# A change to a kernel

A Trainium2 kernel in raw Bass. Each change is traced through the code before it is run; then its result is given, and at the end why.

## The inputs

The reference program's inputs, by name, type and shape:

~~~text
x: float32 [6250, 160]
src: int32 [100000]
dst: int32 [100000]
edge_attr_10: float32 [100000, 10]
edge_attr_12: float32 [100000, 12]
edge_attr_3: float32 [100000, 3]
edge_attr_4: float32 [100000, 4]
edge_attr_64: float32 [100000, 64]
edge_attr_8: float32 [100000, 8]
node_vec1: float32 [6250, 1]
node_vec1_n2: float32 [6250, 1]
node_vec1_n3: float32 [6250, 1]
L0_gnn_W_sc0: float32 [64, 64]
L0_gnn_W_sc1: float32 [32, 32]
L0_gnn_W_l1_0: float32 [64, 64]
L0_gnn_W_l1_1: float32 [32, 32]
L0_gnn_W_fc1: float32 [12, 100]
L0_gnn_W_fc2: float32 [100, 192]
L0_gnn_W_l2_0: float32 [96, 64]
L0_gnn_W_l2_1: float32 [96, 32]
L1_gnn_Ws_sc_a: float32 [64, 64]
L1_gnn_Wv_sc_a: float32 [32, 32]
L1_gnn_Ws_sc_c: float32 [64, 64]
L1_gnn_Wv_sc_c: float32 [32, 32]
L1_gnn_Ws_l1_a: float32 [64, 64]
L1_gnn_Wv_l1_a: float32 [32, 32]
L1_gnn_Ws_l1_c: float32 [64, 64]
L1_gnn_Wv_l1_c: float32 [32, 32]
L1_gnn_W_fc1: float32 [10, 100]
L1_gnn_W_fc2: float32 [100, 192]
L1_gnn_Ws_l2_a: float32 [96, 96]
L1_gnn_Wv_l2_a: float32 [96, 96]
L1_gnn_Ws_l2_c: float32 [96, 96]
L1_gnn_Wv_l2_c: float32 [96, 96]
L1_gnn_Ws_l3: float32 [96, 64]
L1_gnn_Wv_l3: float32 [96, 32]
L2_gnn_W_skip0: float32 [64, 96]
L2_gnn_W_skip1: float32 [32, 32]
L2_gnn_W_nl0: float32 [64, 64]
L2_gnn_W_nl1: float32 [32, 32]
L2_gnn_W_fc1: float32 [64, 64]
L2_gnn_W_fc2: float32 [64, 224]
L2_gnn_W_out_s: float32 [96, 96]
L2_gnn_W_out_v: float32 [128, 32]
L3_gnn_sc_w0: float32 [64, 64]
L3_gnn_sc_w1: float32 [32, 32]
L3_gnn_lin1_w0: float32 [64, 64]
L3_gnn_lin1_w1: float32 [32, 32]
L3_gnn_fc_w1: float32 [8, 64]
L3_gnn_fc_w2: float32 [64, 192]
L3_gnn_lin2_w0: float32 [96, 64]
L3_gnn_lin2_w1: float32 [96, 32]
L3_gnn_lin3_w: float32 [96, 1]
~~~

## The kernel

This version passes the check below. Parts that the changes do not touch are left out, as marked.

~~~python
from contextlib import ExitStack
import numpy as np
import concourse.bass as bass
from concourse import mybir
F32 = mybir.dt.float32
I32 = mybir.dt.int32
BF16 = mybir.dt.bfloat16
U16 = mybir.dt.uint16
ALU = mybir.AluOpType
ACT = mybir.ActivationFunctionType
N = 6250
E = 100000
D = 160
BN = 123
NB = 51
NPAD = BN * NB
LAST = N - (NB - 1) * BN
EC = 782
EPAD = 128 * EC
NOKEY = NPAD - 1
G = 4
GE = 128 * G
NG = 252
ROWS = EPAD + GE
RA, RB = 36, 72
CHA, CHB = 34, 16
NCHA = EC // CHA
SB0, SB1 = 102, 144
SBU = (1, 1, 1, 1)
NT0 = 49
SLOOP = NT0 * sum(SBU)
assert SB0 + 2 * SLOOP + 2 * SB1 == EC and EC % CHA == 0
BLK, LAG = 4, 10
ND, KT = 13, 3
NBK = -(-NB // BLK)
def chunks(c0, n):
    return [(c, min(CHB, c0 + n - c)) for c in range(c0, c0 + n, CHB)]
BCH = [chunks(0, SB0), chunks(SB0 + SLOOP, SB1), chunks(SB0 + 2 * SLOOP + SB1, SB1)]
BL0 = [SB0, SB0 + SLOOP + SB1]
MAGIC = 12582912.0
C_S, C_X = float(np.sin(np.pi / 8)), float(np.cos(np.pi / 8))
R3 = float(np.sqrt(3.0))
LAYERS = [
    dict(t="A", kf=12, c0=0, hid=100, wn=192, vb=96, ch=128, nch=3, scale=float(1 / np.sqrt(12.0)), fn=ACT.Silu),
    dict(t="A", kf=10, c0=12, hid=100, wn=192, vb=96, ch=128, nch=3, scale=1.0, fn=ACT.Silu),
    dict(t="B", kf=64, c0=0, hid=64, wn=224, vb=128, ch=120, nch=4, scale=1.0, fn=ACT.Relu),
    dict(t="A", kf=8, c0=22, hid=64, wn=192, vb=96, ch=128, nch=3, scale=float(1 / np.sqrt(8.0)), fn=ACT.Silu),
]
YC, SRCC, LOCC = 30, 34, 35
SHC, DSTC, LOCB, POSC = 64, 69, 70, 71
_INS = [
# ... lines 52 to 60 left out
def program(nc, A, out):
    ctx = ExitStack()
    with ctx:
        def sb(name, shape, dt=F32):
            return ctx.enter_context(nc.sbuf_tensor(name, shape, dt))
        def sem(name):
            return ctx.enter_context(nc.semaphore(name))
        TA = nc.dram_tensor("TA", (ROWS, RA), F32).ap()
        TB = nc.dram_tensor("TB", (ROWS, RB), F32).ap()
        PB = nc.dram_tensor("PB", (EPAD, RB - 64), F32).ap()
        HT = nc.dram_tensor("HT", (NPAD, D), F32).ap()
        SC = nc.dram_tensor("SC", (NPAD, 192), F32).ap()
        X = sb("X", [BN, NB, D])
        ACC = sb("ACC", [128, NB * 4 * BN])
        WK = sb("WK", [128, 11736])
        NP = WK[:, 8704:11736]
        PS = ctx.enter_context(nc.psum_tensor("PS", [128, 4096], F32))
# ... lines 78 to 81 left out
        SA, SCC = sb("SA", [BN, NB]), sb("SCC", [BN, NB])
        STT = sb("STT", [BN, NB, 6])
        MV = sb("MV", [BN, NB, 2])
        VE, RS, NM = sb("VE", [BN, NB]), sb("RS", [BN, NB]), sb("NM", [BN, NB])
        ANG, KK, SN, CS = sb("ANG", [BN, NB]), sb("KK", [BN, NB]), sb("SN", [BN, NB]), sb("CS", [BN, NB])
        TI = [sb("TIA", [64, 256], I32), sb("TIB", [64, 256], I32)]
        BKO = [sb("BKOA", [128, 256]), sb("BKOB", [128, 256])]
        NIF = sb("NIF", [1, 1])
        NI = [sb("NIA", [1, 1], I32), sb("NIB", [1, 1], I32)]
        FLG = sb("FLG", [1, 1], I32)
        WS = [sb("WS0", [64, 128]), sb("WS1", [128, 128]), sb("WS2", [64, 160]), sb("WS3", [64, 128])]
        KV = [sb("KV0", [96, 192]), sb("KV1", [96, 2, 192]), sb("KV2", [96, 192]), sb("KV3", [96, 192])]
        F1 = [sb(f"F1_{l}", [p["kf"], p["hid"]]) for l, p in enumerate(LAYERS)]
        FB = [sb(f"FB{l}", [6 * p["kf"], p["hid"]], BF16) if l != 2 else None for l, p in enumerate(LAYERS)]
# ... lines 96 to 103 left out
        OS = [ACC[0:96, 24000 + o:24000 + o + n] for o, n in ((0, 64), (64, 128), (192, 96), (288, 64))]
        OV = [ACC[0:p, 24352 + o:24352 + o + n] for o, n, p in ((0, 32, 96), (32, 64, 96), (96, 32, 128), (128, 32, 96))]
        OS[1], OV[1] = (t.rearrange("p (a n) -> p a n", a=2) for t in (OS[1], OV[1]))
        WO = [sb(f"WO{l}", [p["ch"], p["nch"], (160, 320, 192, 160)[l]]) for l, p in enumerate(LAYERS)]
        L3W = sb("L3W", [96, 1])
        ZERO = sb("ZERO", [128, 1])
        RSC = sb("RSC", [128, 2])
        def wk(a, n, p=128):
            return WK[0:p, a:a + n]
# ... lines 113 to 118 left out
        PX = ACC[:, 0:EC * (RB - 64)].rearrange("p (c f) -> p c f", f=RB - 64)
# ... lines 120 to 125 left out
        LT, ONE = NP[:, 0:128], NP[:, 128:256]
        CNT, INC, OFF = (NP[:, 256 + i * NB:256 + (i + 1) * NB] for i in range(3))
        CF = NP[:, 410:411]
        GI, CMP, BASF = NP[:, 640:896], NP[0:NB, 896:1152], NP[:, 1152:1408]
        GRP, DD, DDB, NGF = NP[0:NB, 411:412], NP[0:NB, 412:413], NP[0:NB, 1408:1536], NP[0:1, 413:414]
        ICC = NP[0:NB, 414:415]
        at = 0
        def take(n, p=128):
            nonlocal at
            v = WK[0:p, at:at + n]
            at += n
            return v
        TT = [take(G * RB) for _ in range(4)]
        GB = [take(G * D).rearrange("p (t f) -> p t f", t=G) for _ in range(2)]
        ET = [take(GE) for _ in range(2)]
        HH = [take(GE) for _ in range(2)]
        OH = [take(G * BN).rearrange("p (t f) -> p t f", t=G) for _ in range(2)]
        MS = [take(G * 480) for _ in range(2)]
# ... lines 144 to 149 left out
        tx = take(G * 96).rearrange("p (t c f) -> p t c f", t=G, c=3)
        assert at <= 11736, at
        twf = tw.rearrange("p t c f -> p (t c f)")
        XS = [twf[:, i * 144:(i + 1) * 144].bitcast(BF16).rearrange("p (t f) -> p t f", t=G) for i in range(4)]
        XR = twf[:, 576:624].rearrange("p (t f) -> p t f", t=G)
        SL = [tx.rearrange("p t c f -> p (t c f)")[:, u * RB:(u + 2) * RB] for u in range(4)]
        stageM = [WK[:, 5464 + i * CHB * RB:5464 + (i + 1) * CHB * RB] for i in range(2)]
        h = [NP[0:BN, i * 160:(i + 1) * 160] for i in range(4)]
        hT = [NP[:, 640 + i * 384:1024 + i * 384].rearrange("p (a n) -> p a n", a=3) for i in range(2)]
        EV = [NP[0:BN, 1408 + i * 352:1760 + i * 352] for i in range(2)]
        SK = [NP[0:BN, 2112 + i * 192:2304 + i * 192] for i in range(2)]
        OUTB = WK[0:BN, 0:NB * D].rearrange("p (j d) -> p j d", j=NB)
        SB = 10
        SK3 = [WK[0:BN, NB * D + i * SB * D:NB * D + (i + 1) * SB * D].rearrange("p (j d) -> p j d", j=SB) for i in range(2)]
        OO = [WK[0:BN, 2432 + i * 192:2624 + i * 192] for i in range(2)]
        SG = [WK[0:BN, 2816 + i * 96:2912 + i * 96] for i in range(2)]
        FP = [WK[0:BN, 3008 + i * 160:3168 + i * 160] for i in range(2)]
        hz = [WK[0:BN, 3328 + i * 320:3648 + i * 320] for i in range(2)]
        RW = [NP[0:96, 1856 + i * 96:1952 + i * 96] for i in range(4)]
        RWT = [NP[0:96, 2368 + i * 96:2464 + i * 96] for i in range(4)]
        RW3s, RW3v = NP[0:96, 2880:2944], NP[0:96, 2944:2976]
        def bank(i, n=512, p=128):
            return PS[0:p, i * 512:i * 512 + n]
        psW = [PS[:, i * 1024:(i + 1) * 1024].rearrange("p (t f) -> p t f", t=G) for i in range(2)]
        psH, psT = bank(4), bank(5)
# ... lines 175 to 178 left out
        psC = [bank(4), bank(5)]
        nT, nR = [bank(4), bank(5)], [bank(6), bank(7)]
        s_key, s_x, s_ld, s_w, s_ws, s_sh = (sem(n) for n in ("s_key", "s_x", "s_ld", "s_w", "s_ws", "s_sh"))
        s_g, s_gm = sem("s_g"), sem("s_gm")
        s_d, s_a, s_p = sem("s_d"), sem("s_a"), sem("s_p")
        s_zf = sem("s_zf")
        s_cn, s_cp, s_pos, s_bk = sem("s_cn"), sem("s_cp"), sem("s_pos"), sem("s_bk")
        s_sq, s_sqd, s_shd = sem("s_sq"), sem("s_sqd"), sem("s_shd")
        s_fl, s_gc, s_gi, s_gd, s_gq, s_rk = (sem(n) for n in ("s_fl", "s_gc", "s_gi", "s_gd", "s_gq", "s_rk"))
        s_nx, s_tb, s_free, s_tab = sem("s_nx"), sem("s_tb"), sem("s_free"), sem("s_tab")
        s_stg, s_prep = [sem("s_stg0"), sem("s_stg1")], sem("s_prep")
        s_ra, s_rb = [sem("s_ra0"), sem("s_ra1")], [sem("s_rb0"), sem("s_rb1")]
        s_bl, s_bs = ([sem(f"{n}{i}") for i in range(4)] for n in ("s_bl", "s_bs"))
        s_px = sem("s_px")
        s_ve, s_sd, s_st = sem("s_ve"), sem("s_sd"), sem("s_st")
        s_h, s_tp, s_ht, s_po, s_ev, s_xn = (sem(n) for n in ("s_h", "s_tp", "s_ht", "s_po", "s_ev", "s_xn"))
        s_hd = [[sem(f"s_hd{l}{i}") for i in range(2)] for l in range(4)]
        s_oo, s_xo, s_wz, s_wo, s_pa, s_ox, s_tl = (sem(n) for n in ("s_oo", "s_xo", "s_wz", "s_wo", "s_pa", "s_ox", "s_tl"))
        s_sk = [[sem(f"s_sk{l}{i}") for i in range(2)] for l in (2, 3)]
        s_o, s_sg, s_hz = sem("s_o"), sem("s_sg"), sem("s_hz")
        s_an, s_sn = sem("s_an"), sem("s_sn")
        s_az, s_le, s_out = sem("s_az"), sem("s_le"), sem("s_out")
        s_sep, s_xp = sem("s_sep"), sem("s_xp")
        s_rt, s_rc = sem("s_rt"), sem("s_rc")
        class Edge:
            def __init__(self, l):
                self.L = [sem(f"e{l}_L{i}") for i in range(4)]
                self.G = [sem(f"e{l}_G{i}") for i in range(2)]
                self.H = [sem(f"e{l}_H{i}") for i in range(2)] if l != 2 else None
                self.T, self.E, self.F1, self.S, self.F2, self.M, self.A, self.V, self.D, self.N = (
                    sem(f"e{l}_{n}") for n in ("T", "E", "F1", "S", "F2", "M", "A", "V", "D", "N"))
        EG = [Edge(l) for l in range(4)]
        block = ctx.enter_context(nc.Block())
        NKEYS = 2
        loads = []
        def kron(l, a, col, W):
            t = KV[l][:, a, :] if l == 1 else KV[l][:, :]
            for c in range(3):
                loads.append((t[32 * c:32 * c + 32, col + 32 * c:col + 32 * c + 32], W))
# ... lines 218 to 241 left out
        for l, p in enumerate(LAYERS):
            ns = 96 if l == 2 else 64
            for a in range(2 if l == 1 else 1):
# ... lines 245 to 248 left out
                for f0, m, col, nn, src in blocks:
                    for k in range(p["nch"]):
                        x0, x1 = max(f0, k * p["ch"]), min(f0 + m, (k + 1) * p["ch"])
                        if x0 < x1:
                            places.append((WO[l][x0 - k * p["ch"]:x1 - k * p["ch"], k, col:col + nn],
                                           src[x0 - f0:x1 - f0, :]))
        def ended(lo, t):
            j = t - 1 if lo == 2 else t
            return j // BLK if 0 <= j < NB and (j % BLK == BLK - 1 or j == NB - 1) else None
        for l in (0, 1, 3):
            nf = LAYERS[l]["kf"]
            for i, k in enumerate((0, 1, 2, 0, 1, 0)):
                places.append((FB[l][nf * i:nf * (i + 1), :], FP3[l][k]))
        def htile(l, j):
            return slice(j * BN, (j + 1) * BN)
        @block.sync
        def _(eng):
            eng.dma_start(keyA, A["keya"].rearrange("(p c) -> p c", p=128)).then_inc(s_key, 16)
            eng.dma_start(nxt, A["keyn"].rearrange("(p c) -> p c", p=128)).then_inc(s_nx, 16)
            eng.dma_start(keyB, A["keyb"].rearrange("(p c) -> p c", p=128)).then_inc(s_key, 16)
            eng.dma_start(X[:, :, :], A["x"].rearrange("(j p) d -> p j d", p=BN)).then_inc(s_x, 16)
            for t, n in ((Z1, "z1"), (Z2, "z2"), (Z3[:, :], "z3")):
                eng.dma_start(t, A[n]).then_inc(s_x, 16)
            eng.wait_ge(s_gm, 2)
            with nc.allow_non_contiguous_dma(reason="small strided weights"):
# ... lines 274 to 287 left out
            eng.wait_ge(s_tb, 1)
            eng.dma_start(PB.rearrange("(p c) f -> p (c f)", p=128), ACC[:, 0:EC * (RB - 64)]).then_inc(s_px, 16)
            eng.wait_ge(s_px, 16)
            ev = A["eb"].rearrange("(p c) f -> p c f", p=128)
            pv = PB.rearrange("(p c) f -> p c f", p=128)
            def rows_b(t, c, m, sm):
                st = t[:, 0:m * RB].rearrange("p (c f) -> p c f", f=RB)
                eng.dma_start(st[:, :, 0:64], ev[:, c:c + m, :] if isinstance(c, int) else ev[:, bass.ds(c, m), :])\
                   .then_inc(sm, 16)
                eng.dma_start(st[:, :, 64:RB], pv[:, c:c + m, :] if isinstance(c, int) else pv[:, bass.ds(c, m), :])\
                   .then_inc(sm, 16)
            for c, m in BCH[0]:
                eng.wait_ge(s_free, k - 1)
# ... lines 301 to 306 left out
            def put(j):
                eng.wait_ge(s_xo, NB * 3 + j + 1)
                r = BN if j < NB - 1 else LAST
                eng.dma_start(out[j * BN:j * BN + r, :], X[0:r, j, :]).then_inc(s_out, 16)
            for l, p in enumerate(LAYERS):
                e, b = EG[l], 0 if p["t"] == "A" else 1
                R, T = (RA, TA) if b == 0 else (RB, TB)
# ... lines 314 to 317 left out
                if l:
                    eng.wait_ge(s_le, l)
                eng.wait_ge(s_bk, NKEYS)
                n = eng.value_load(NI[b][0:1, 0:1], min_val=NT0 + 1, max_val=NG // 4 - 1)
                def load(i, u):
                    eng.wait_ge(e.M, i * 4 + (u + 1))
                    eng.wait_ge(e.N, i * 4 + (u + 1))
                    r = eng.value_load(TI[b][32:33, bass.ds(i * 4 + (u + 1), 1)], min_val=0, max_val=EPAD)
                    eng.dma_start(TT[u][:, 0:G * R], T[bass.ds(r, GE), :].rearrange("(p t) f -> p (t f)", t=G))\
                       .then_inc(e.L[u], 16)
                if l < 2:
                    def slot(i, u):
                        if not isinstance(i, int) or l:
                            eng.wait_ge(s_bs[u], i * (16 * SBU[u]) + 16 * SBU[u] * NT0 * l)
                            eng.sem_inc(s_sep, 1)
                        rows_b(SL[u], i * sum(SBU) + (BL0[l] + sum(SBU[:u])), SBU[u], s_bl[u])
                    for u in range(4):
                        load(0, u)
                    eng.wait_ge(s_xn, NB * (l + 1))
                    for i in range(2):
                        eng.wait_ge(s_hd[l][i], 16 * (NB - NB // 2 if i == 0 else NB // 2))
                    for u in range(4):
                        slot(0, u)
                    with eng.Fori(1, NT0) as i:
                        for u in range(4):
                            load(i, u)
                            if SBU[u]:
                                slot(i, u)
                with eng.Fori(NT0 if l < 2 else 0, n + 1) as i:
                    for u in range(4):
                        load(i, u)
                for u in range(4):
                    eng.wait_ge(e.L[u], n * 16 + 16)
                eng.sem_inc(s_sep, 1)
                if l < 2:
                    eng.wait_ge(s_le, l + 1)
                    for c, m in BCH[l + 1]:
                        eng.wait_ge(s_free, k - 1)
                        rows_b(stageM[k % 2], c, m, s_stg[k % 2])
                        k += 1
                if l == 2:
                    for j in range(NB):
                        eng.wait_ge(s_o if j >= 2 else s_le, j - 1 if j >= 2 else l + 1)
                        eng.dma_start(SK[j % 2], SC[htile(l, j), :]).then_inc(s_sk[0][j % 2], 16)
                if l == 3:
                    eng.sem_inc(s_tl, 1)
                    eng.wait_ge(s_le, 4)
                    for k in range(-(-NB // SB)):
                        if k >= 2:
                            for j in range((k - 2) * SB, (k - 1) * SB):
                                put(j)
                        m = min(SB, NB - k * SB)
                        eng.dma_start(SK3[k % 2][:, 0:m, :],
                                      SC[k * SB * BN:(k * SB + m) * BN, 0:160].rearrange("(j p) d -> p j d", p=BN))\
                           .then_inc(s_sk[1][k % 2], 16)
            for j in range((-(-NB // SB) - 2) * SB, NB):
                put(j)
            eng.wait_ge(s_out, 16 * NB)
        @block.gpsimd
        def _(eng):
# ... lines 378 to 403 left out
            def fill(st, sl):
                eng.tensor_copy(st[:, :, SRCC:SRCC + 1].bitcast(I32), keyB[:, sl].unsqueeze(2)).then_inc(s_prep, 1)
                eng.tensor_scalar(st[:, :, LOCC:LOCC + 1], keyA[:, sl].unsqueeze(2), 1.0, None, ALU.add).then_inc(s_prep, 1)
            def place(T, ps, st, sm):
                for q in range(st.shape[1]):
                    eng.indirect_dma_start(out=T[:, :], out_offset=bass.IndirectOffsetOnAxis(ap=ps(q), axis=0),
                                           in_=st[:, q, :], in_offset=None).then_inc(sm, 16)
            eng.wait_ge(s_key, 32)
            eng.wait_ge(s_fl, 1)
# ... lines 413 to 454 left out
            for l, p in enumerate(LAYERS):
                e, b = EG[l], 0 if p["t"] == "A" else 1
                R, vc = (RA, SRCC) if b == 0 else (RB, DSTC)
                if l == 0:
                    eng.wait_ge(s_bk, NKEYS)
                    eng.wait_ge(s_px, 16)
                    eng.memset(ACC[:, 0:NB * p["nch"] * BN], 0.0).then_inc(s_az, 1)
                elif l <= 2:
                    move(BCH[l], stageM)
                if l == 2:
                    for u in range(4):
                        eng.wait_ge(s_bs[u], 16 * SBU[u] * NT0 * 2)
                    eng.sem_inc(s_tab, 1)
                eng.wait_ge(s_bk, NKEYS)
                n = eng.value_load(NI[b][0:1, 0:1], min_val=NT0 + 1, max_val=NG // 4 - 1)
                m = 32 if l >= 2 else 16
                eng.wait_ge(s_hd[l][0], m * (NB - NB // 2))
                eng.wait_ge(s_hd[l][1], m * (NB // 2))
                def gather(i, u):
                    idx = TT[u][:, 0:G * R].rearrange("p (t f) -> p t f", t=G)
                    eng.wait_ge(e.L[u], i * 16 + 16)
                    eng.wait_ge(e.M, i * 4 + (u + 3))
                    eng.sem_inc(s_sep, 1)
                    for t in range(G):
                        eng.indirect_dma_start(
                            out=GB[u % 2][:, t, :], out_offset=None, in_=HT[:, :],
                            in_offset=bass.IndirectOffsetOnAxis(ap=idx[:, t, vc:vc + 1].bitcast(I32), axis=0))\
                           .then_inc(e.H[u % 2] if l != 2 and t == G - 1 else e.G[u % 2], 16)
                def scatter(i, u):
                    r = SBU[u]
                    st = SL[u][:, 0:r * RB].rearrange("p (c f) -> p c f", f=RB)
                    eng.wait_ge(s_bl[u], i * 32 + (32 * NT0 * l + 32))
                    eng.sem_inc(s_sep, 1)
                    place(TB, lambda q: st[:, q, POSC:POSC + 1].bitcast(I32), st, s_bs[u])
                def pause(i, u):
                    eng.wait_ge(e.G[u % 2], i * 96 + (u // 2 * 48 + 48))
                if l < 2:
                    with eng.Fori(0, NT0) as i:
                        for u in range(4):
                            scatter(i, u)
                            gather(i, u)
                            pause(i, u)
                with eng.Fori(NT0 if l < 2 else 0, n) as i:
                    for u in range(4):
                        gather(i, u)
                        if l != 2:
                            pause(i, u)
        @block.tensor
        def _(eng):
            eng.wait_ge(s_gm, 2)
            eng.wait_ge(s_g, 11)
            eng.wait_ge(s_gm, 4)
            for b in range(NKEYS):
                eng.wait_ge(s_cn, b + 1)
                eng.matmul(psO[0][:, 0:NB], LT, CNT, start=True, stop=True)
                eng.matmul(psO[1][:, 0:NB], ONE, CNT, start=True, stop=True)
                if b == 0:
# ... lines 512 to 528 left out
            def phase(lo, ln):
# ... lines 530 to 546 left out
                def mnode(j):
                    base = ln * NB
                    eng.wait_ge(s_ht, base + j + 1)
                    if base + j >= 2:
                        eng.wait_ge(s_ev, base + j - 1)
                    o = nR[j % 2][0:BN, :]
                    t = hT[j % 2]
# ... lines 554 to 570 left out
                def mout(j):
                    base = lo * NB
                    if j >= 4:
                        if lo == 2:
                            eng.wait_ge(s_o, j - 3)
                        elif lo == 3:
                            eng.wait_ge(s_ox, j - 3)
# ... lines 578 to 580 left out
                    for k in range(nch):
                        m = eng.matmul(psO[j % 4][0:BN, 0:nc_], acc[:, j, k, :], WO[lo][:, k, :],
                                       start=(k == 0), stop=(k == nch - 1))
                    m.then_inc(s_oo, 1)
                if lo is not None:
                    eng.wait_ge(s_wo, 16 * len(places))
# ... lines 587 to 603 left out
            for l, p in enumerate(LAYERS):
# ... lines 605 to 608 left out
                R = RA if b == 0 else RB
                eng.wait_ge(s_xn, base + NB)
                eng.wait_ge(s_ev, base + NB)
                eng.wait_ge(s_bk, NKEYS)
                n = eng.value_load(NI[b][0:1, 0:1], min_val=NT0 + 1, max_val=NG // 4 - 1)
# ... lines 614 to 631 left out
                def edge_f1(i, u, d):
                    q = (u + d) % 2
                    eng.wait_ge(e.E, i * 4 + (u + d + 1))
                    if not (isinstance(i, int) and i * 4 + u + d == 0):
                        eng.wait_ge(e.S, i * 4 + (u + d))
                    eng.sem_inc(s_sep, 1)
                    if l != 2:
                        m = eng.matmul(psH[0:hid, :], FB[l][:, :], ET[q].bitcast(BF16)[0:6 * kf_, 0:GE], start=True, stop=True)
                    else:
                        m = eng.matmul(psH[0:hid, :], F1[l][:, :], ET[q][0:kf_, :], start=True, stop=True)
                    m.then_inc(e.F1, 1)
                def edge_f2(i, u, d):
                    q = (u + d) % 2
                    eng.wait_ge(e.S, i * 4 + (u + d + 1))
                    eng.wait_ge(e.M, i * 4 + (u + d + 3))
                    for t in range(G):
                        m = eng.matmul(psW[q][:, t, 0:wn], HH[q][0:hid, t * 128:(t + 1) * 128], F2[l][:, :],
                                       start=True, stop=True)
                    m.then_inc(e.F2, 1)
                def edge_a(i, u):
                    q = u % 2
                    ms = MS[q][:, 0:G * nm].rearrange("p (t f) -> p t f", t=G)
                    eng.wait_ge(e.M, i * 4 + (u + 5))
                    eng.wait_ge(e.N, i * 4 + (u + 5))
                    eng.wait_ge(e.V, i * 4 + (u + 1))
                    for k in range(nch):
                        for t in range(G):
                            m = eng.matmul(psA[q][0:ch, k * BN:(k + 1) * BN], ms[:, t, k * ch:(k + 1) * ch], OH[q][:, t, :],
                                           start=(t == 0), stop=(t == G - 1))
                    m.then_inc(e.A, 1)
# ... lines 662 to 667 left out
                edge_f2(0, 0, 0)
                eng.wait_ge(s_az, l + 1)
                eng.matmul(psA[1][0:ch, 0:nch * BN], ACC[0:1, 0:ch], ACC[0:1, 0:nch * BN], start=True, stop=True).then_inc(e.A, 1)
                with eng.Fori(0, n) as i:
                    for u in range(4):
# ... lines 673 to 680 left out
                eng.wait_ge(e.S, n * 4 + 2)
                eng.wait_ge(s_le, l + 1)
                phase(l, l + 1 if l < 3 else None)
        @block.scalar
        def _(eng):
# ... lines 686 to 688 left out
            def phase(lo, ln):
                if ln is not None:
                    eng.sem_inc(EG[ln].N, 4)
                def root(k):
                    eng.wait_ge(s_ve, ln * NBK + k + 1)
                    sl = slice(k * BLK, min(NB, (k + 1) * BLK))
                    eng.activation(VE[:, sl], VE[:, sl], ACT.Sqrt).then_inc(s_sd, 1)
                def hid_(j):
                    base = ln * NB
                    eng.wait_ge(s_st, ln * NBK + j // BLK + 1)
                    if ln == 1 and j >= 4:
                        eng.wait_ge(s_hz, j - 3)
                    elif j >= 4:
                        eng.wait_ge(s_tp, base + j - 3)
                    elif ln:
                        eng.wait_ge(s_tp, base)
                        if ln == 2:
                            eng.wait_ge(s_hz, NB)
                    eng.activation(h[j % 4], X[:, j, :], ACT.Relu, bias=NM[:, j:j + 1], scale=RS[:, j:j + 1])\
                       .then_inc(s_h, 1)
                def evac(j):
                    base = ln * NB
                    eng.wait_ge(s_po, base + j + 1)
                    if j >= 2:
                        eng.wait_ge(s_hd[ln][j % 2], (32 if ln >= 2 else 16) * (j // 2))
                    if base + j >= 2:
                        eng.wait_ge(s_xn, base + j - 1)
                    w = 352 if ln == 2 else 320
                    eng.activation(EV[j % 2][:, 0:w], nR[j % 2][0:BN, 0:w], ACT.Copy,
                                   scale=Z1[:, j:j + 1] if ln in (0, 3) else 1.0).then_inc(s_ev, 1)
                def store(j):
                    eng.wait_ge(s_ev, ln * NB + j + 1)
                    eng.dma_start(HT[htile(ln, j), :], EV[j % 2][:, 0:160]).then_inc(s_hd[ln][j % 2], 16)
                    if ln >= 2:
                        k = 192 if ln == 2 else 160
                        eng.dma_start(SC[htile(ln, j), 0:k], EV[j % 2][:, 160:160 + k]).then_inc(s_hd[ln][j % 2], 16)
                def gate(j):
                    eng.wait_ge(s_o, j + 1)
                    if j >= 2:
                        eng.wait_ge(s_xo, 2 * NB + j - 1)
                    eng.activation(SG[j % 2], OO[j % 2][:, 0:96], ACT.Sigmoid).then_inc(s_sg, 1)
                def clear(j):
                    if j == 0:
                        eng.wait_ge(s_wz, 5)
                        if lo == 1:
                            a = NB * LAYERS[1]["nch"] * BN
                            eng.activation(ACC[:, a:], ZERO[:, :].to_broadcast([128, NB * BN]), ACT.Copy)
                    eng.wait_ge(s_oo, lo * NB + j + 1)
                    m = LAYERS[lo]["nch"] * BN
                    x = eng.activation(ACC[:, j * m:(j + 1) * m], ZERO[:, :].to_broadcast([128, m]), ACT.Copy)
                    if j == NB - 1:
                        x.then_inc(s_az, 1)
                def spare(j):
                    eng.wait_ge(s_oo, lo * NB + j + 1)
                    eng.activation(OUTB[:, j, :], psO[j % 4][0:BN, 0:160], ACT.Copy).then_inc(s_ox, 1)
                if lo == 3:
                    eng.wait_ge(s_tl, 1)
                for t in range(NB + (LAG + 1 if ln is not None else 0)):
                    n = t - LAG
                    if lo == 3:
                        spare(t)
                        if t == 11:
                            eng.wait_ge(s_an, 1)
                            eng.activation(SN[:, :], SN[:, :], ACT.Sin).then_inc(s_sn, 1)
                            eng.activation(CS[:, :], CS[:, :], ACT.Sin).then_inc(s_sn, 1)
                    if lo == 2 and 1 <= t <= NB:
                        gate(t - 1)
                    if lo is not None and lo < 3 and 2 <= t < NB + 2:
                        clear(t - 2)
                    if ln is not None:
                        k = ended(lo, t - 1)
                        if k is not None:
                            root(k)
                        if 0 <= n + 3 < NB:
                            hid_(n + 3)
                        if n >= 1:
                            evac(n - 1)
                        if n >= 2:
                            store(n - 2)
                if ln is not None:
                    store(NB - 1)
            phase(None, 0)
            for l, p in enumerate(LAYERS):
                kf_, hid, vb = p["kf"], p["hid"], p["vb"]
                base = l * NB
                e, b = EG[l], 0 if p["t"] == "A" else 1
                eng.wait_ge(s_bk, NKEYS)
                n = eng.value_load(NI[b][0:1, 0:1], min_val=NT0 + 1, max_val=NG // 4 - 1)
                def edge_e(i, u, d):
                    eng.wait_ge(e.T, i * 4 + (u + d + 1))
                    if not (isinstance(i, int) and i * 4 + u + d < 2):
                        eng.wait_ge(e.F1, i * 4 + (u + d - 1))
                    if l != 2:
                        m = eng.activation(ET[(u + d) % 2].bitcast(BF16)[0:6 * kf_, 0:GE], psTb[0:6 * kf_, 0:GE], ACT.Copy)
                    else:
                        m = eng.activation(ET[(u + d) % 2][0:kf_, :], psT[0:kf_, :], ACT.Copy)
                    m.then_inc(e.E, 1)
                def edge_s(i, u, d):
                    eng.wait_ge(e.F1, i * 4 + (u + d + 1))
                    if not (isinstance(i, int) and i * 4 + u + d < 2):
                        eng.wait_ge(e.F2, i * 4 + (u + d - 1))
                    eng.activation(HH[(u + d) % 2][0:hid, :], psH[0:hid, :], p["fn"], scale=p["scale"]).then_inc(e.S, 1)
# ... lines 791 to 794 left out
                def edge_n(i, u):
                    q = u % 2
                    R, y1 = (RB, SHC) if l == 2 else (RA, YC + 1)
                    tb = TT[u][:, 0:G * R].rearrange("p (t f) -> p t f", t=G)
                    m4 = MS[q][:, 0:G * (96 + 3 * vb)].rearrange("p (t f) -> p t f", t=G)
                    eng.wait_ge(e.D, i * (4 * ND) + (u * ND + KT))
                    for t in range(G):
                        for c in range(3):
                            m = eng.activation(m4[:, t, 96 + vb * c:160 + vb * c], tt_[q][:, t, :], ACT.Copy,
                                               scale=tb[:, t, y1 + c:y1 + c + 1])
                    m.then_inc(e.N, 1)
                with eng.Fori(0, n) as i:
                    for u in range(4):
                        edge_n(i, u)
                        edge_e(i, u, 2)
                        edge_s(i, u, 2)
                eng.wait_ge(s_le, l + 1)
                phase(l, l + 1 if l < 3 else None)
        @block.vector
        def _(eng):
            own = 0
            def v(ins):
                nonlocal own
                own += 1
                ins.then_inc(s_d, 1)
                return own
            def w_(k=None):
                eng.wait_ge(s_d, own if k is None else k)
            eng.wait_ge(s_key, 32)
            eng.wait_ge(s_nx, 16)
            v(eng.memset(z16, 0.0))
            def rank(ps, b, sm):
                k = 0
                v_ = 0
                for q in range(NB):
                    t = (cum, kf)[q % 2]
                    eng.tensor_tensor_scan(t, masks[:, q, :], z16, OFF[:, q:q + 1], ALU.add, ALU.add).then_inc(sm, 1)
                    v_ += 1
                    eng.wait_ge(sm, v_)
                    eng.copy_predicated(pos, masks[:, q, :].bitcast(U16), t).then_inc(sm, 1)
                    v_ += 1
                eng.wait_ge(sm, v_)
                eng.tensor_copy(ps, pos).then_inc(s_pos, 1)
            for b, key in enumerate((keyA, keyB)):
# ... lines 839 to 877 left out
                w_()
                eng.tensor_scalar(NI[b][:, :], NIF[:, :], float(NT0 + 1), None, ALU.max).then_inc(s_gd, 1)
                eng.wait_ge(s_gd, b + 1)
                eng.wait_ge(s_gq, b + 1)
# ... lines 882 to 885 left out
                w_()
                eng.tensor_scalar(TI[b][32:33, :], BASF[32:33, :], 0.0, float(EPAD), ALU.max, ALU.min).then_inc(s_bk, 1)
                eng.wait_ge(s_bk, b + 1)
                if b == 0:
# ... lines 890 to 924 left out
            def mul(t, c):
                v(eng.tensor_scalar(t, t, float(c), None, ALU.mult))
# ... lines 927 to 943 left out
            eng.wait_ge(s_rt, 1)
            eng.tensor_copy(NP[0:96, 2368:2752], psN[0][0:96, 0:384]).then_inc(s_rc, 1)
            eng.wait_ge(s_rt, 2)
            for a in range(2):
# ... lines 948 to 966 left out
            def phase(lo, ln):
# ... lines 968 to 971 left out
                def stats(k):
                    js = range(k * BLK, min(NB, (k + 1) * BLK))
                    sl = slice(js[0], js[-1] + 1)
                    if lo is not None:
                        eng.wait_ge(s_xo, lo * NB + js[-1] + 1)
                    for j in js:
                        v(eng.bn_stats(STT[:, j, :], X[:, j, :]))
                    w_()
                    for j in js:
                        v(eng.bn_aggr(MV[:, j, :], STT[:, j, :]))
                    w_()
                    eng.tensor_scalar(VE[:, sl], MV[:, sl, 1], 1e-5, None, ALU.add).then_inc(s_ve, 1)
                def norm(k):
                    sl = slice(k * BLK, min(NB, (k + 1) * BLK))
                    eng.wait_ge(s_sd, ln * NBK + k + 1)
                    v(eng.reciprocal(RS[:, sl], VE[:, sl]))
                    w_()
                    eng.scalar_tensor_tensor(out=NM[:, sl], in0=MV[:, sl, 0], scalar=-1.0, in1=RS[:, sl],
                                             op0=ALU.mult, op1=ALU.mult).then_inc(s_st, 1)
                def hscale(j):
                    eng.wait_ge(s_h, NB + j + 1)
                    if j >= 2:
                        eng.wait_ge(s_tp, NB + j - 1)
                    for c0, m in ((0, 64), (64, 96)):
                        o = hz[j % 2][:, 2 * c0:2 * c0 + 2 * m].rearrange("p (a f) -> p a f", a=2)
                        x = eng.tensor_tensor(o, h[j % 4][:, c0:c0 + m].unsqueeze(1).to_broadcast([BN, 2, m]),
                                              ZZ[:, :, j:j + 1].to_broadcast([BN, 2, m]), ALU.mult)
                    x.then_inc(s_hz, 1)
                def hcopy(j):
                    base = ln * NB
                    eng.wait_ge(s_tp, base + j + 1)
                    if base + j >= 2:
                        eng.wait_ge(s_po, base + j - 1)
                    t, o = hT[j % 2], nT[j % 2].rearrange("p (a n) -> p a n", a=4)
                    r, a = (128, 3) if ln == 1 else (64, 2)
                    eng.tensor_copy(t[0:r, 0, 0:BN], o[0:r, 0, 0:BN])
                    eng.tensor_copy(t[0:96, 1:a, 0:BN], o[0:96, 1:a, 0:BN]).then_inc(s_ht, 1)
                def xnode(j):
                    eng.wait_ge(s_ev, ln * NB + j + 1)
                    if ln < 2:
                        eng.tensor_tensor(X[:, j, :], X[:, j, :], EV[j % 2][:, 160:320], ALU.add).then_inc(s_xn, 1)
                    else:
                        eng.sem_inc(s_xn, 1)
                if lo == 3:
                    eng.wait_ge(s_pa, 1)
                    v(eng.tensor_tensor(ANG[:, :], nT[0][0:BN, 0:NB], Z1, ALU.mult))
                    w_()
                    for T, ph in ((SN, 0.0), (CS, 0.25)):
                        v(eng.tensor_scalar(KK[:, :], ANG[:, :], float(1 / (2 * np.pi)), ph, ALU.mult, ALU.add))
                        w_()
# ... lines 1022 to 1039 left out
                def fin2(j):
                    eng.wait_ge(s_sg, j + 1)
                    o, s, f = OO[j % 2], SG[j % 2], FP[j % 2]
                    v(eng.tensor_tensor(f[:, 0:64], o[:, 0:64], s[:, 0:64], ALU.mult))
                    v(eng.tensor_tensor(f[:, 64:160].rearrange("p (c w) -> p c w", c=3),
                                        o[:, 96:192].rearrange("p (c w) -> p c w", c=3),
                                        s[:, 64:96].unsqueeze(1).to_broadcast([BN, 3, 32]), ALU.mult))
                    w_()
                    eng.tensor_tensor(X[:, j, :], X[:, j, :], f, ALU.add).then_inc(s_xo, 1)
                def xout(j):
                    base = lo * NB
                    if lo < 3:
                        eng.wait_ge(s_oo, base + j + 1)
                    o = psO[j % 4][0:BN, :]
                    if lo == 0:
                        eng.scalar_tensor_tensor(out=X[:, j, :], in0=o[:, 0:160], scalar=Z1[:, j:j + 1], in1=X[:, j, :],
                                                 op0=ALU.mult, op1=ALU.add).then_inc(s_xo, 1)
                    elif lo == 1:
                        v(eng.scalar_tensor_tensor(out=X[:, j, :], in0=o[:, 0:160], scalar=SA[:, j:j + 1], in1=X[:, j, :],
                                                   op0=ALU.mult, op1=ALU.add))
                        w_()
                        eng.scalar_tensor_tensor(out=X[:, j, :], in0=o[:, 160:320], scalar=SCC[:, j:j + 1], in1=X[:, j, :],
                                                 op0=ALU.mult, op1=ALU.add).then_inc(s_xo, 1)
                    elif lo == 2:
                        eng.wait_ge(s_sk[0][j % 2], 16 * (j // 2 + 1))
                        if j >= 2:
                            eng.wait_ge(s_xo, base + j - 1)
                        eng.tensor_tensor(OO[j % 2], o[:, 0:192], SK[j % 2], ALU.add).then_inc(s_o, 1)
                    else:
                        k = j // SB
                        eng.wait_ge(s_sk[1][k % 2], 16 * (k // 2 + 1))
                        eng.wait_ge(s_ox, j + 1)
                        v(eng.scalar_tensor_tensor(out=X[:, j, :], in0=SK3[k % 2][:, j % SB, :], scalar=CS[:, j:j + 1],
                                                   in1=X[:, j, :], op0=ALU.mult, op1=ALU.add))
                        w_()
                        eng.scalar_tensor_tensor(out=X[:, j, :], in0=OUTB[:, j, :], scalar=SN[:, j:j + 1], in1=X[:, j, :],
                                                 op0=ALU.mult, op1=ALU.add).then_inc(s_xo, 1)
                for t in range(NB + (LAG + 1 if ln is not None else 0)):
                    n = t - LAG
                    if lo is not None and t < NB:
                        xout(t)
                    if lo == 2 and 1 <= t <= NB:
                        fin2(t - 1)
                    if ln is not None:
                        if ln == 1 and 0 <= n + 2 < NB:
                            hscale(n + 2)
                        if 0 <= n + 1 < NB:
# ... lines 1087 to 1100 left out
            for l, p in enumerate(LAYERS):
# ... lines 1102 to 1105 left out
                R = RA if b == 0 else RB
                yc, lc = (YC, LOCC) if b == 0 else (SHC, LOCB)
                eng.wait_ge(s_az, l + 1)
                eng.wait_ge(s_bk, NKEYS)
                n = eng.value_load(NI[b][0:1, 0:1], min_val=NT0 + 1, max_val=NG // 4 - 1)
                ch, na = p["ch"], p["nch"] * BN
                acc = ACC[0:ch, 0:NB * na].rearrange("p (j f) -> p j f", j=NB)
                def parts(u):
                    c0, kf = p["c0"], p["kf"]
                    ef = TT[u][:, 0:G * RA].rearrange("p (t f) -> p t f", t=G)[:, :, c0:c0 + kf]
                    x, xr = XS[u], XR[:, :, 0:kf]
                    hh = x[:, :, 0:3 * kf].rearrange("p t (a f) -> p t a f", a=3)
                    mm = x[:, :, 3 * kf:5 * kf].rearrange("p t (a f) -> p t a f", a=2)
                    return (lambda: eng.tensor_copy(hh, ef.unsqueeze(2).to_broadcast([128, G, 3, kf])),
                            lambda: eng.tensor_tensor(xr, ef, x[:, :, 0:kf], ALU.subtract),
                            (lambda: eng.tensor_copy(mm, xr.unsqueeze(2).to_broadcast([128, G, 2, kf])),
                             lambda: eng.tensor_tensor(x[:, :, 5 * kf:6 * kf], xr, x[:, :, 3 * kf:4 * kf], ALU.subtract)))
                if l != 2:
                    eng.wait_ge(s_xn, NB * (l + 1))
                    m = 32 if l >= 2 else 16
                    eng.wait_ge(s_hd[l][0], m * (NB - NB // 2))
                    eng.wait_ge(s_hd[l][1], m * (NB // 2))
                    for u in range(3):
                        eng.wait_ge(e.L[u], 16)
                        x0, x1, x2 = parts(u)
                        for x in (x0, x1) + x2:
                            v(x())
                            w_()
                    eng.sem_inc(s_xp, 1)
                def bucket(i, u):
                    return eng.value_load(TI[b][0:1, bass.ds(i * 4 + u, 1)], min_val=0, max_val=NB - 1)
                def add(i, u, q, j):
                    eng.wait_ge(e.A, i * 4 + (u + 2))
                    eng.tensor_tensor(acc[:, bass.ds(j, 1), :], acc[:, bass.ds(j, 1), :],
                                      psA[q][0:ch, 0:na].unsqueeze(1), ALU.add).then_inc(e.V, 1)
                with eng.Fori(0, n) as i:
                    for u in range(4):
# ... lines 1143 to 1148 left out
                        W = psW[q]
                        done = 0
                        def op(ins):
                            nonlocal done
                            ins.then_inc(e.D, 1)
                            done += 1
                            return done
                        def need(k):
                            eng.wait_ge(e.D, i * (4 * ND) + (u * ND + k))
# ... lines 1158 to 1245 left out
                eng.tensor_tensor(acc[:, bass.ds(j, 1), :], acc[:, bass.ds(j, 1), :],
                                  psA[1][0:ch, 0:na].unsqueeze(1), ALU.add).then_inc(s_le, 1)
                eng.wait_ge(s_le, l + 1)
                phase(l, l + 1 if l < 3 else None)
def kernel(**inputs):
# ... lines 1251 to 1255 left out
    def rows(t, n):
        return _np.concatenate([t, _np.zeros((n - t.shape[0],) + t.shape[1:], t.dtype)])
    def key(t):
        return _np.concatenate([t, _np.full((EPAD - E,), NOKEY, t.dtype)])
    host = dict(a)
    order = _np.concatenate([_np.arange(64), 64 + _np.arange(96).reshape(32, 3).T.ravel()])
# ... lines 1262 to 1273 left out
    for name in _INS:
        t = host[name]
        arrays[f"in_{name}"] = t
        args[name] = nc.dram_tensor(f"in_{name}", t.shape, _mybir.dt.from_np(t.dtype), kind="ExternalInput").ap()
    o = nc.dram_tensor("out_0", (N, D), _mybir.dt.float32, kind="ExternalOutput").ap()
# ... lines 1279 to 1284 left out
~~~

## The check

Each version is built for the chip and then run in the instruction-level simulator with its race detector on. The run must end, and the outputs must be finite and agree with the reference within bounds. A version can fail by a data race, a semaphore race, a deadlock, NaN or inf, wrong values, a read of memory that it has not written, or a refusal by the build. The simulator fills memory that was never written with NaN and refuses most reads of bytes that still belong to an earlier tile.

## Change 1, to the kernel above

~~~diff
--- before.py
+++ after.py
@@ -31,6 +31,7 @@
 SLOOP = NT0 * sum(SBU)
 assert SB0 + 2 * SLOOP + 2 * SB1 == EC and EC % CHA == 0
 BLK, LAG = 4, 10
+NEV, NSK = 5, 4
 ND, KT = 13, 3
 NBK = -(-NB // BLK)
 def chunks(c0, n):
@@ -156,8 +157,11 @@
         stageM = [WK[:, 5464 + i * CHB * RB:5464 + (i + 1) * CHB * RB] for i in range(2)]
         h = [NP[0:BN, i * 160:(i + 1) * 160] for i in range(4)]
         hT = [NP[:, 640 + i * 384:1024 + i * 384].rearrange("p (a n) -> p a n", a=3) for i in range(2)]
-        EV = [NP[0:BN, 1408 + i * 352:1760 + i * 352] for i in range(2)]
-        SK = [NP[0:BN, 2112 + i * 192:2304 + i * 192] for i in range(2)]
+        EV0 = [NP[0:BN, 1408 + i * 320:1728 + i * 320] for i in range(NEV)]
+        EV1 = [WK[0:BN, 1152 + i * 352:1504 + i * 352] for i in range(3)]
+        EV1 += [NP[0:BN, 1408 + i * 352:1760 + i * 352] for i in range(NEV - 3)]
+        EVL = [EV0, EV1, EV1, EV1]
+        SK = [WK[0:BN, 4480 + i * 192:4672 + i * 192] for i in range(NSK)]
         OUTB = WK[0:BN, 0:NB * D].rearrange("p (j d) -> p j d", j=NB)
         SB = 10
         SK3 = [WK[0:BN, NB * D + i * SB * D:NB * D + (i + 1) * SB * D].rearrange("p (j d) -> p j d", j=SB) for i in range(2)]
@@ -192,9 +196,9 @@
         s_px = sem("s_px")
         s_ve, s_sd, s_st = sem("s_ve"), sem("s_sd"), sem("s_st")
         s_h, s_tp, s_ht, s_po, s_ev, s_xn = (sem(n) for n in ("s_h", "s_tp", "s_ht", "s_po", "s_ev", "s_xn"))
-        s_hd = [[sem(f"s_hd{l}{i}") for i in range(2)] for l in range(4)]
+        s_hd = [sem(f"s_hd{i}") for i in range(NEV)]
         s_oo, s_xo, s_wz, s_wo, s_pa, s_ox, s_tl = (sem(n) for n in ("s_oo", "s_xo", "s_wz", "s_wo", "s_pa", "s_ox", "s_tl"))
-        s_sk = [[sem(f"s_sk{l}{i}") for i in range(2)] for l in (2, 3)]
+        s_sk = [[sem(f"s_sk2{i}") for i in range(NSK)], [sem(f"s_sk3{i}") for i in range(2)]]
         s_o, s_sg, s_hz = sem("s_o"), sem("s_sg"), sem("s_hz")
         s_an, s_sn = sem("s_an"), sem("s_sn")
         s_az, s_le, s_out = sem("s_az"), sem("s_le"), sem("s_out")
@@ -261,6 +265,20 @@
                 places.append((FB[l][nf * i:nf * (i + 1), :], FP3[l][k]))
         def htile(l, j):
             return slice(j * BN, (j + 1) * BN)
+        def stored(ln, j):
+            k = j % NEV
+            return 16 * sum((2 if x >= 2 else 1) * sum(1 for y in range(j if x == ln else NB) if y % NEV == k)
+                            for x in range(ln + 1))
+        def all_stored(ln):
+            return [16 * sum((2 if x >= 2 else 1) * sum(1 for y in range(NB) if y % NEV == k) for x in range(ln + 1))
+                    for k in range(NEV)]
+        def store(eng, ln, j):
+            ev, sm = EVL[ln][j % NEV], s_hd[j % NEV]
+            eng.wait_ge(s_ev, ln * NB + j + 1)
+            eng.dma_start(HT[htile(ln, j), :], ev[:, 0:160]).then_inc(sm, 16)
+            if ln >= 2:
+                k = 192 if ln == 2 else 160
+                eng.dma_start(SC[htile(ln, j), 0:k], ev[:, 160:160 + k]).then_inc(sm, 16)
         @block.sync
         def _(eng):
             eng.dma_start(keyA, A["keya"].rearrange("(p c) -> p c", p=128)).then_inc(s_key, 16)
@@ -334,8 +352,8 @@
                     for u in range(4):
                         load(0, u)
                     eng.wait_ge(s_xn, NB * (l + 1))
-                    for i in range(2):
-                        eng.wait_ge(s_hd[l][i], 16 * (NB - NB // 2 if i == 0 else NB // 2))
+                    for x in range(NEV):
+                        eng.wait_ge(s_hd[x], all_stored(l)[x])
                     for u in range(4):
                         slot(0, u)
                     with eng.Fori(1, NT0) as i:
@@ -356,9 +374,12 @@
                         rows_b(stageM[k % 2], c, m, s_stg[k % 2])
                         k += 1
                 if l == 2:
-                    for j in range(NB):
-                        eng.wait_ge(s_o if j >= 2 else s_le, j - 1 if j >= 2 else l + 1)
-                        eng.dma_start(SK[j % 2], SC[htile(l, j), :]).then_inc(s_sk[0][j % 2], 16)
+                    for t in range(NB + LAG + 1):
+                        if t < NB:
+                            eng.wait_ge(s_o if t >= NSK else s_le, t - NSK + 1 if t >= NSK else l + 1)
+                            eng.dma_start(SK[t % NSK], SC[htile(l, t), 0:192]).then_inc(s_sk[0][t % NSK], 16)
+                        if t > LAG:
+                            store(eng, 3, t - LAG - 1)
                 if l == 3:
                     eng.sem_inc(s_tl, 1)
                     eng.wait_ge(s_le, 4)
@@ -467,9 +488,9 @@
                     eng.sem_inc(s_tab, 1)
                 eng.wait_ge(s_bk, NKEYS)
                 n = eng.value_load(NI[b][0:1, 0:1], min_val=NT0 + 1, max_val=NG // 4 - 1)
-                m = 32 if l >= 2 else 16
-                eng.wait_ge(s_hd[l][0], m * (NB - NB // 2))
-                eng.wait_ge(s_hd[l][1], m * (NB // 2))
+                eng.wait_ge(s_xn, NB * (l + 1))
+                for x in range(NEV):
+                    eng.wait_ge(s_hd[x], all_stored(l)[x])
                 def gather(i, u):
                     idx = TT[u][:, 0:G * R].rearrange("p (t f) -> p t f", t=G)
                     eng.wait_ge(e.L[u], i * 16 + 16)
@@ -499,6 +520,12 @@
                         gather(i, u)
                         if l != 2:
                             pause(i, u)
+                if l == 2:
+                    m = p["nch"] * BN
+                    for j in range(NB):
+                        eng.wait_ge(s_oo, l * NB + j + 1)
+                        x = eng.memset(ACC[:, j * m:(j + 1) * m], 0.0)
+                    x.then_inc(s_az, 1)
         @block.tensor
         def _(eng):
             eng.wait_ge(s_gm, 2)
@@ -709,19 +736,13 @@
                 def evac(j):
                     base = ln * NB
                     eng.wait_ge(s_po, base + j + 1)
-                    if j >= 2:
-                        eng.wait_ge(s_hd[ln][j % 2], (32 if ln >= 2 else 16) * (j // 2))
-                    if base + j >= 2:
-                        eng.wait_ge(s_xn, base + j - 1)
+                    if stored(ln, j):
+                        eng.wait_ge(s_hd[j % NEV], stored(ln, j))
+                    if base + max(j - NEV + 1, 0):
+                        eng.wait_ge(s_xn, base + max(j - NEV + 1, 0))
                     w = 352 if ln == 2 else 320
-                    eng.activation(EV[j % 2][:, 0:w], nR[j % 2][0:BN, 0:w], ACT.Copy,
+                    eng.activation(EVL[ln][j % NEV][:, 0:w], nR[j % 2][0:BN, 0:w], ACT.Copy,
                                    scale=Z1[:, j:j + 1] if ln in (0, 3) else 1.0).then_inc(s_ev, 1)
-                def store(j):
-                    eng.wait_ge(s_ev, ln * NB + j + 1)
-                    eng.dma_start(HT[htile(ln, j), :], EV[j % 2][:, 0:160]).then_inc(s_hd[ln][j % 2], 16)
-                    if ln >= 2:
-                        k = 192 if ln == 2 else 160
-                        eng.dma_start(SC[htile(ln, j), 0:k], EV[j % 2][:, 160:160 + k]).then_inc(s_hd[ln][j % 2], 16)
                 def gate(j):
                     eng.wait_ge(s_o, j + 1)
                     if j >= 2:
@@ -753,7 +774,7 @@
                             eng.activation(CS[:, :], CS[:, :], ACT.Sin).then_inc(s_sn, 1)
                     if lo == 2 and 1 <= t <= NB:
                         gate(t - 1)
-                    if lo is not None and lo < 3 and 2 <= t < NB + 2:
+                    if lo in (0, 1) and 2 <= t < NB + 2:
                         clear(t - 2)
                     if ln is not None:
                         k = ended(lo, t - 1)
@@ -763,10 +784,10 @@
                             hid_(n + 3)
                         if n >= 1:
                             evac(n - 1)
-                        if n >= 2:
-                            store(n - 2)
-                if ln is not None:
-                    store(NB - 1)
+                        if n >= 2 and ln < 3:
+                            store(eng, ln, n - 2)
+                if ln is not None and ln < 3:
+                    store(eng, ln, NB - 1)
             phase(None, 0)
             for l, p in enumerate(LAYERS):
                 kf_, hid, vb = p["kf"], p["hid"], p["vb"]
@@ -1009,7 +1030,7 @@
                 def xnode(j):
                     eng.wait_ge(s_ev, ln * NB + j + 1)
                     if ln < 2:
-                        eng.tensor_tensor(X[:, j, :], X[:, j, :], EV[j % 2][:, 160:320], ALU.add).then_inc(s_xn, 1)
+                        eng.tensor_tensor(X[:, j, :], X[:, j, :], EVL[ln][j % NEV][:, 160:320], ALU.add).then_inc(s_xn, 1)
                     else:
                         eng.sem_inc(s_xn, 1)
                 if lo == 3:
@@ -1061,10 +1082,10 @@
                         eng.scalar_tensor_tensor(out=X[:, j, :], in0=o[:, 160:320], scalar=SCC[:, j:j + 1], in1=X[:, j, :],
                                                  op0=ALU.mult, op1=ALU.add).then_inc(s_xo, 1)
                     elif lo == 2:
-                        eng.wait_ge(s_sk[0][j % 2], 16 * (j // 2 + 1))
+                        eng.wait_ge(s_sk[0][j % NSK], 16 * (j // NSK + 1))
                         if j >= 2:
                             eng.wait_ge(s_xo, base + j - 1)
-                        eng.tensor_tensor(OO[j % 2], o[:, 0:192], SK[j % 2], ALU.add).then_inc(s_o, 1)
+                        eng.tensor_tensor(OO[j % 2], o[:, 0:192], SK[j % NSK], ALU.add).then_inc(s_o, 1)
                     else:
                         k = j // SB
                         eng.wait_ge(s_sk[1][k % 2], 16 * (k // 2 + 1))
@@ -1122,9 +1143,8 @@
                              lambda: eng.tensor_tensor(x[:, :, 5 * kf:6 * kf], xr, x[:, :, 3 * kf:4 * kf], ALU.subtract)))
                 if l != 2:
                     eng.wait_ge(s_xn, NB * (l + 1))
-                    m = 32 if l >= 2 else 16
-                    eng.wait_ge(s_hd[l][0], m * (NB - NB // 2))
-                    eng.wait_ge(s_hd[l][1], m * (NB // 2))
+                    for x in range(NEV):
+                        eng.wait_ge(s_hd[x], all_stored(l)[x])
                     for u in range(3):
                         eng.wait_ge(e.L[u], 16)
                         x0, x1, x2 = parts(u)
~~~

### Trace

1. Hunks in order.
 - `NEV, NSK = 5, 4` added.
 - `EV` becomes `EVL`: `EV0` is five 320-wide slots in NP; `EV1` is three 352-wide slots in WK plus two in NP. `SK` becomes four slots in WK.
 - `s_hd` goes from 8 semaphores to 5, shared over layers; `s_sk` goes from 4 to 6.
 - `stored`, `all_stored` and a shared `store` are added.
 - Sync: waits on `s_hd`; the layer-2 loop loads SK four deep and issues the layer-3 stores.
 - GpSimd: a wait on `s_xn`, new `s_hd` waits, and memsets of ACC after layer 2.
 - Scalar: `evac` waits, `clear` only for lo 0 and 1, `store` only for ln < 3.
 - Vector: `xnode`, `xout` and the `s_hd` waits follow the new names.

2. Bytes. `take` gives TT 0..1152, GB 1152..2432, ET to 3456, HH to 4480, OH to 5464, MS to 9304. EV1 slots 0-2 occupy 1152, 1504 and 1856, up to 2208, inside GB. EV1 slots 3 and 4 are NP 1408..2112, exactly the two old EV slots. EV0 ends at 1408+5*320 = 3008, and NP is 3032 wide. SK is 4480..5248, inside OH. Phase scratch OO, SG, FP and hz covers 2432..3968; stageM starts at 5464; h and hT end at NP 1408. No two phase buffers overlap. The slots lie inside WK, which does not grow.

3. Is GB free when `evac` writes EV1? Scalar runs `eng.wait_ge(s_le, l + 1)` before `phase`. That increment is on Vector's last add, which waits on `e.A` of the last edge group, so the gathers of layer l have been consumed. The GpSimd loop issues exactly n*4 gathers and only `load` runs to n+1, which touches TT. In the other direction, `gather` of the next layer writes GB after `eng.wait_ge(s_xn, NB * (l + 1))` and all five `s_hd` waits. The first covers `xnode` reading `EVL[ln][...]`, the second the store DMAs. The `s_xn` wait and the `s_hd` waits together therefore close the GB overlap.

4. Counts. `stored(0, 5)`: slot 0, one earlier store, 16. `stored(0,3)` is 0, so no wait. `stored(1,0)`: slot 0 holds j = 0,5,...,50, 11 stores, 176. `stored(2,7)`: slot 2 has 10+10 stores plus one doubled, 16*22 = 352. `all_stored(3)` for slot 0 is 16*(11+11+22+22) = 1056. Each wait demands every increment issued to that semaphore so far, including both DMAs of a pair. The Trainium skill's DMA page warns that two DMAs in flight on one semaphore make a partial value meaningless; here only the full sum is awaited, and the next store on a slot follows an `evac` that waited for the previous one.

5. Can later increments satisfy an old `all_stored(l)` wait? Layer l+1 stores need edge layer l finished. That needs GpSimd gathers, which sit behind its own wait; Vector waits before its edge loop for l = 0, 1, 3; sync waits for l < 2 before the slots that scatter needs. No waiter can be overtaken. For ln=3 the issuer changes from scalar to sync, but `evac(3, 0..4)` waits `stored(3, j)`, all earlier layers, and sync's `s_ev` wait follows it.

6. `evac` on `s_xn`: j=4 at ln=1 waits 51, j=5 waits 52, meaning `xnode(0)` has read slot 0; j=50 waits 51+46 = 97, meaning `xnode(45)`, same slot 0. That matches depth five.

7. Does EV0 in NP collide during `phase(None, 0)`? Slots 3 and 4 (2368..3008) cover RWT and RW3s. The Vector copy into 2368:2752 and its later waits on `s_rt` precede Vector's phase; `s_po` comes from matmuls needing `hcopy`, and the TensorE page says matmuls complete in program order. The readers of RWT on the tensor queue are in left-out lines, so that part is not decided here. SL is the last `take` and may lie over these slots, but `slot(0, u)` stands after `s_xn` and the `s_hd` loop. XS is written by Vector after the same waits. Sources of `places` visible in print are in ACC (OS, OV); FP3's place is not printed.

8. SK over OH. The first SK DMA waits `s_le` at 3, after the last matmul that reads OH. At t=4 sync waits `s_o` ≥ 1, so `xout(0)` has read slot 0; t=50 waits 47, `xout(46)`, slot 2, right. `xout(4)` waits `s_sk[0][0]` ≥ 32. OH is next written by Vector itself, after `fin2`'s waits on `s_sg`, which stand behind `gate`'s waits on `s_o` and so cover its reads of SK.

9. Can the sync loop deadlock? At t=11 it loads SK 11 (`s_o` ≥ 8), then `store(eng, 3, 0)` waits `s_ev` ≥ 154. Scalar does `evac(0)` at its t=11, after `gate(10)`, needing `s_o` ≥ 11, that is SK 10, already issued. In general store j needs SK up to j+10, issued one trip before. `evac(j)` needs store j-5, issued at t=j+6, and `xnode(j-5)`. At the tail, t=61 stores j=50; `evac(50)` stands at scalar t=61, after all gates. The loop drains. Left-out `mnode` and `hcopy` positions bear on this, but printed ones are earlier than what the store needs.

10. SC rows: `htile` ignores l, so `store(3, j)` overwrites the rows SK j loaded. For j=0, sync has waited `s_o` ≥ 8, so that load landed. For j=47 (t=58) the last `s_o` wait was only 47; does anything else order it? `evac(47)` follows `gate(50)` on scalar, which waited `s_o` ≥ 51, and `s_ev` carries that to sync. HT is likewise no longer gathered, since `s_le` has reached 3.

11. ACC clearing on GpSimd. `memset` of SBUF is legal there. Memset j waits `s_oo` ≥ 102+j+1, after the last matmul reading slice j. 51 slices of 492 cover the 18819 columns layer 3 uses. Only the last memset increments `s_az`, to 4; each Q7 core takes its own partitions and begins an instruction after finishing its share of the one before, so the last completion covers the earlier slices. Vector and tensor wait `s_az` ≥ 4. The s_az order is GpSimd, scalar lo=0, scalar lo=1, GpSimd. The removed `s_wz` wait matters only to the first clears. Nothing in phase(2,3) printed waits on GpSimd, so blocking there is harmless.

12. Names: no printed use of `EV[`, two-index `s_hd` or the old scalar `store` remains. GpSimd's `m` is now set in the l == 2 block only and `gather` does not read it.

13. Weighing: no printed line gives a fault. The riskiest new access is EV1 inside GB, closed by GpSimd's `s_xn` wait together with `all_stored(l)`; next is EV0 slots 3 and 4 over the RWT bytes, whose remaining readers are unprinted. A pass is forecast, with a data race the likeliest alternative.

Verdict before the run: it passes the check (chance of passing: 84 in 100).

### Result

The version passed the check. It also gave the right result on a Trainium2 chip.

## Why change 1 passed

A near version failed with a data race:

~~~text
RaceCondition: Single-core race (core 0)
WRITE(WK) without proper synchronization with prior op WRITE(WK) that updates s_stg0 to 304, but this WRITE only waited on s_stg0 >= 288. Both are SDMA packets (numbered per (queue, engine) ring, over the whole run, in the order their producers registered them): prior is packets on HWDGE queue of SP (qSPDynamicHW) engines 0,1,2,3,4,5,6,7,8,9,10,11,12,13,14,15 (#762 on engine 0); current is packets on HWDGE queue of SP (qSPDynamicHW) engines 0,1,2,3,4,5,6,7,8,9,10,11,12,13,14,15 (#766 on engine 0): same ring (engine 0), but no packet from #762 up to (not including) #766 carries DMB or WB, and a [cut]
[cut]
~~~

From that version to this one:

~~~diff
--- before.py
+++ after.py
@@ -353,6 +353,6 @@
                         load(0, u)
                     eng.wait_ge(s_xn, NB * (l + 1))
-                    for k in range(NEV):
-                        eng.wait_ge(s_hd[k], all_stored(l)[k])
+                    for x in range(NEV):
+                        eng.wait_ge(s_hd[x], all_stored(l)[x])
                     for u in range(4):
                         slot(0, u)
@@ -490,6 +490,6 @@
                 n = eng.value_load(NI[b][0:1, 0:1], min_val=NT0 + 1, max_val=NG // 4 - 1)
                 eng.wait_ge(s_xn, NB * (l + 1))
-                for k in range(NEV):
-                    eng.wait_ge(s_hd[k], all_stored(l)[k])
+                for x in range(NEV):
+                    eng.wait_ge(s_hd[x], all_stored(l)[x])
                 def gather(i, u):
                     idx = TT[u][:, 0:G * R].rearrange("p (t f) -> p t f", t=G)
@@ -1144,6 +1144,6 @@
                 if l != 2:
                     eng.wait_ge(s_xn, NB * (l + 1))
-                    for k in range(NEV):
-                        eng.wait_ge(s_hd[k], all_stored(l)[k])
+                    for x in range(NEV):
+                        eng.wait_ge(s_hd[x], all_stored(l)[x])
                     for u in range(3):
                         eng.wait_ge(e.L[u], 16)
~~~

The weak place is the name of a loop variable. In the sync block, `k` is the running chunk counter: `eng.wait_ge(s_free, k - 1)` gates each stageM load, and `rows_b(stageM[k % 2], c, m, s_stg[k % 2])` with `k += 1` chooses the buffer. In layers 0 and 1 the new wait loop stands between two uses of that counter. Python keeps a loop variable after its loop, so `for k in range(NEV)` leaves `k` at 4. This version writes `for x in range(NEV)`, and the counter survives.

The near version differs in that name alone. With `k` reset to 4, the waits on `s_free` ask for 3, 4 and so on, values likely long reached, so nothing holds a load back until its buffer is free. Its message fits: an SDMA write to WK, with a prior write to WK that takes `s_stg0` to 304, while the later one had waited only for `s_stg0 >= 288`, both on the SP queue. `s_stg0` is the semaphore of `stageM[0]`.

The rule comes from the code (the scope of `k`) and the message. The DMA page agrees: two DMAs through one queue are not ordered, only the full semaphore count is. The old loop used `i`, which left `k` alone.

The trace in hindsight. The forecast was right, but the trace never checked that the loop variable `x` leaves sync's counter `k` alone; step 1 names only "Sync: waits on `s_hd`". Steps 3 to 6 and 10 did close the risks of slots and counts.

Step 1's "`s_sk` goes from 4 to 6" holds: the old list, two for each of layers 2 and 3, is 4 and the new one 4 + 2 = 6. Recounts of 176, 352, 1056, 97 and 18819 hold. Step 2's "No two phase buffers overlap" is too broad, since it holds only within one phase: EV1 slots 3 and 4, at NP 1408..2112, lie inside EV0, and they are first written after edge layer 0, whose waits cover the layer-0 stores and `xnode` reads. 

Step 7 left RWT's readers undecided on unprinted lines, and step 9 leaned on the unprinted positions of `mnode` and `hcopy`; the pass settles both for the simulator, and the right result on the chip is one run.

To carry over. When a change adds a Python loop inside a block that keeps a running counter across sections, check that the loop variable does not reuse the counter's name, since the waits and buffer choices built later would follow the overwritten value.
